# Layer norm, windowed and global attention, and routed experts, per batch

A Trainium2 kernel in raw Bass, and a series of changes to it. Each change is traced through the code, then its result is given.

The kernel handles four batches as one FIRST section, a BODY section for three passes and a LAST section, and every compute engine walks the same step list and picks out its own kinds. TensorE fills PSUM banks: score, max and projection tiles rotate through rings of three, attention sums go to bank 6, those of GLOBAL's second half to bank 7, and expert sums to bank 7. ScalarE turns each score tile into one of six `prob` slots with `Exp`, a `pv` step multiplies the slot into the bank of its sums, and `norm` copies the finished sums to SBUF. VectorE, the Pool engine and the sync queue do the reductions, products, stores and most of the loads. The counters `filled` and `emptied` per bank, and named ones such as `pv_done`, order the engines, with thresholds that grow with the batch index `b`.

## The inputs

The reference program's inputs, by name, type and shape:

~~~text
L0_attn_x: float32 [4, 1024, 128]
L0_attn_w_qkv: float32 [128, 384]
L0_attn_b_qkv: float32 [384]
L0_attn_w_out: float32 [128, 128]
L0_attn_b_out: float32 [128]
L0_ffn_gate_w: float32 [16, 128]
L0_ffn_gate_bias: float32 [16]
L0_ffn_Wg: float32 [16, 64, 128]
L0_ffn_Wu: float32 [16, 64, 128]
L0_ffn_Wd: float32 [16, 128, 64]
L0_ffn_Ws_g: float32 [128, 128]
L0_ffn_Ws_u: float32 [128, 128]
L0_ffn_Ws_d: float32 [128, 128]
~~~

## The kernel

This version passes the check below. Parts that the changes do not touch are left out, as marked.

~~~python
from contextlib import ExitStack
import concourse.bass as bass
from concourse import mybir
F32 = mybir.dt.float32
F32R = mybir.dt.float32r
F16 = mybir.dt.float16
BF16 = mybir.dt.bfloat16
ALU = mybir.AluOpType
ACT = mybir.ActivationFunctionType
AX_X = mybir.AxisListType.X
P = 128
B, S, D = 4, 1024, 128
H, HD = 16, 8
HG = H // 4
HEADS = (1, 2, 3, 0)
GLOBAL = HG - 1
WINDOW = 32
BLK = 32
NBLK = S // BLK
CH = 512
NCH = S // CH
TPC = CH // P
NT = S // P
BPC = CH // BLK
LOC = CH // (2 * BLK)
E, TOPK, NGRP, TOPG = 16, 4, 4, 2
I = 64
EP = E // 2
NUP = EP + 1
ROUTE_SCALE = 2.5
LN_EPS = 1e-5
Q_SCALE = float(HD) ** -0.5
QTR = 256
ATT, EXP = (0, 1, 2), (3, 4, 5)
ACC, Y = 6, 7
BANKS = 8
LAG_PV = 4
LAG_DOWN = 3
NPROB = 6
NHID = 5
NWT = 3
SPLIT_PAIR = 6
MAX_BEFORE = 1
MAX_BEHIND = 2
CTX0 = 26
CTX1 = 38
ROUTE_PARTS = 7
C32 = {"ident": 128, "vmask": HG * BLK, "eye32": BLK, "onerow": 1, "lower": NGRP * NGRP, "win": 2 * BLK, "win0": 2 * BLK}
C16 = {"q_a": HG * P, "q_b": HG * P, "k_a": HG * P, "k_b": HG * P, "negmax": P, "eye": P}
CBF = {"identb": 128, "win": CH, "win0": CH}
def fields(sizes):
    at, out = 0, {}
    for name, n in sizes.items():
        out[name] = (at, at + n)
        at += n
    return out, at
def global_tiles():
    return [(j, c, max(BLK * j, CH * c), CH * (c + 1) - max(BLK * j, CH * c))
            for c in range(NCH) for j in range(BPC * (c + 1))]
def global_max_tiles():
    return [(j, c, min(CH, BLK * (j + 1) - CH * c)) for j in range(NBLK) for c in range(j // BPC + 1)]
GT, GM = global_tiles(), global_max_tiles()
CUT = BPC
SCORES = [NBLK // LOC] * (HG - 1) + [len(GT)]
SCORES_BEFORE = [sum(SCORES[:g]) for g in range(HG + 1)]
MAXES = [NBLK // LOC] * (HG - 1) + [len(GM)]
COST = {"up": 1920, "down": 860, "q": 640, "k": 2688, "v": 350, "vn": 860, "qsel": 516, "ksel": 516,
# ... lines 68 to 70 left out
COLUMN = {"score": 0.54, "max": 0.9, "pv": 2.7}
PAUSES = {"pads": 10, "maxdone": 2500, "global0": 2500, "global1": 2500, "xT": 450, "q": 1547, "qk": 2600,
          "route": 450, "cwT": 1116, "out": 2, "z": 1750, "experts": 3, "second": 3, "routing": 3, "values": 3,
          "rest": 1275, "ctx": 5, "early": 2486}
def pause(name):
    return ("pause", PAUSES[name])
def cost(s):
    kind = s[0]
    if kind == "pause":
        return s[1]
    if kind in COLUMN and s[1] == GLOBAL:
        return 60 + (GM if kind == "max" else GT)[s[2]][-1] * COLUMN[kind]
    return COST.get(kind, 0)
def merged(a, b):
    at_a, at_b = sum(map(cost, a)) or 1, sum(map(cost, b)) or 1
    out, i, done_a, done_b = [], 0, 0, 0
    for step in a:
        while i < len(b) and (done_b + cost(b[i]) / 2) / at_b <= done_a / at_a:
            done_b += cost(b[i])
            out.append(b[i])
            i += 1
        out.append(step)
        done_a += cost(step)
    return out + b[i:]
WEIGHT_TILES = [("weights", kind, lo, min(lo + 4, NUP)) for kind in range(3) for lo in range(0, NUP, 4)]
def prepare_steps():
    return ([("xT", 0), ("xT", 1), pause("xT"), ("gate",)]
            + merged([pause("q"), ("q", 0), ("k", 0), ("q", 1), ("k", 1), pause("qk")] + heads_ready(0) + [pause("route")],
                     [pause("routing")] + [("route", i) for i in range(ROUTE_PARTS)]))
def value_steps():
    return [step for c in range(NCH) for step in [("vn", c)] + [("v", c, i) for i in range(4)]]
def heads_ready(g):
    maxes = [("max", g, n) for n in range(MAXES[g])]
    half = CUT if g == GLOBAL else MAXES[g] // 2
    return ([("qsel", g, c) for c in range(NCH)] + [("ksel", g, c) for c in range(NCH)] + [("pads", g), pause("pads")]
            + maxes[:half] + [("maxdone", g, 0), ("kpads", g)] + maxes[half:] + [("maxdone", g, 1)])
def operands(g):
    return [("qfull", g, c) for c in range(NCH)]
def run_steps(g, first=0, last=None):
    out, last = [], SCORES[g] if last is None else last
    for n in range(first, last + LAG_PV):
        if n < last:
            out.append(("score", g, n))
        if n >= first + LAG_PV:
            out.append(("pv", g, n - LAG_PV))
    return out
def expert_steps(c):
    out = []
    for t in range(NUP + LAG_DOWN):
        if 1 <= t <= NUP:
            out.append(("times", c, t - 1))
        if t < NUP:
            out.append(("up", c, t))
        if t >= LAG_DOWN:
            out.append(("down", c, t - LAG_DOWN))
    return out
def gate_steps(c):
    return [("z", c), pause("z"), ("z2", c)]
FIRST_EXPERTS = expert_steps(0) + gate_steps(0)
SPLIT = FIRST_EXPERTS.index(("up", 0, SPLIT_PAIR))
def output_steps():
    return [("ctx", 1, 0), pause("ctx"), ("ctx", 1, 1), ("proj", 0), ("mul", 0), ("proj", 1), ("mul", 1), ("outT", 0), ("outT", 1)]
def batch_steps(more):
    local = operands(0) + ([("stats",)] if more else [])
    for g in range(GLOBAL - 1):
        if more and g == 1:
            local += [("ln", 0), ("ln", 1)]
        local += merged(run_steps(g), heads_ready(g + 1) + [pause("maxdone")] + operands(g + 1)) + [("norm", g, 0)]
    ready = heads_ready(GLOBAL)
    cut = ready.index(("kpads", GLOBAL)) + 1
    local += merged(run_steps(GLOBAL - 1), ready[:cut] + [pause("global0")]) + [("norm", GLOBAL - 1, 0)]
    local += ready[cut:cut + MAX_BEFORE] + [("qfull", GLOBAL, 0)] + ready[cut + MAX_BEFORE:cut + MAX_BEFORE + MAX_BEHIND]
    local += merged(run_steps(GLOBAL, 0, CUT), ready[cut + MAX_BEFORE + MAX_BEHIND:] + [pause("global1"), ("qfull", GLOBAL, 1)])
    rest = run_steps(GLOBAL, CUT) + [("norm", GLOBAL, 1)]
    rest[CTX0:CTX0] = [("ctx", 0, 0)]
    rest[CTX1:CTX1] = [("ctx", 0, 1)]
    rest = [("norm", GLOBAL, 0), pause("rest")] + rest
    before = merged(local, FIRST_EXPERTS[SPLIT:] + [pause("second")] + expert_steps(1) + gate_steps(1))
    if more:
# ... lines 150 to 154 left out
class Section:
    def __init__(self, steps):
# ... lines 157 to 159 left out
        for s in steps:
# ... lines 161 to 164 left out
            if s[0] == "pv" and s[2] == 0:
                self.add(("acc", s[1], 0), ACC, 0)
            if s == ("pv", GLOBAL, CUT):
                self.add(("acc", GLOBAL, 1), Y, 0)
            if s[0] in ("pv", "down", "norm", "z", "z2", "ln", "stats", "pads", "kpads", "maxdone", "ctx", "route", "times",
                        "mul", "setup", "fill", "ones", "pause"):
                continue
            ahead = s[0] in ("qsel", "ksel", "max") and s[1] == 0
            ring = EXP if s[0] in ("up", "weights", "xT", "q", "k", "gate") or ahead else ATT
# ... lines 174 to 177 left out
    def add(self, tile, bank, signalled):
        self.place[tile] = (bank, self.fills[bank], self.empties[bank])
        self.fills[bank] += signalled
        self.empties[bank] += 1
FIRST = Section([("stats",), ("fill", 0), ("ln", 0), ("ln", 1), ("setup",), ("small",)]
                + merged(prepare_steps(), [("fill", 1)] + WEIGHT_TILES) + [("vbias",), ("ones",)]
                + [("cwT", c) for c in range(NCH)] + merged(value_steps(), FIRST_EXPERTS[:SPLIT]))
BODY = Section(batch_steps(True))
LAST = Section(batch_steps(False))
class At:
    def __init__(self, section, b):
        self.section, self.b, self.steps = section, b, section.steps
        self.next = 0 if section is FIRST else b + 1
    def of(self, step):
        return self.next if step in FIRST_EXPERTS[:SPLIT] else self.b
    def bank(self, tile):
        return self.section.place[tile][0]
    def filled(self, tile):
        bank, fills, _ = self.section.place[tile]
        if self.section is FIRST:
            return fills + 1
        return self.b * BODY.fills[bank] + (FIRST.fills[bank] + fills + 1)
    def free(self, tile):
        bank, _, empties = self.section.place[tile]
        if self.section is FIRST:
            return empties + 1
        return self.b * BODY.empties[bank] + (FIRST.empties[bank] + empties + 1)
    def taken(self, tile):
        return self.free(tile) + 1
def build(nc, x, w_qkv, b_qkv, w_out, b_out, gate_w, gate_bias, Wg, Wu, Wd, Ws_g, Ws_u, Ws_d,
          c32, c16, out):
    with ExitStack() as ctx:
        def sb(name, shape, dt=F32):
            return ctx.enter_context(nc.sbuf_tensor(name, shape, dt))
        def sem(name):
            return ctx.enter_context(nc.semaphore(name))
        banks = [ctx.enter_context(nc.psum_tensor(f"bank{i}", [P, CH], F32)) for i in range(BANKS)]
# ... lines 215 to 218 left out
        def const32(name):
            return k32[:, f32at[name][0]:f32at[name][1]]
        def const16(name, g=0):
            return k16[:, f16at[name][0] + g * P:f16at[name][0] + (g + 1) * P]
        def constbf(name):
            return kbf[:, bfat[name][0]:bfat[name][1]]
# ... lines 225 to 305 left out
        small_loaded = sem("small_loaded")
        weights_loaded = [sem(f"{name}_loaded") for name in ("gates", "ups", "downs")]
        fills_ready = sem("fills_ready")
        rec_ready = sem("rec_ready")
        small_ready = sem("small_ready")
        x_loaded = sem("x_loaded")
        xres_loaded = sem("xres_loaded")
        var_ready = sem("var_ready")
        pow_ready = sem("pow_ready")
        xn_ready = sem("xn_ready")
        xh_ready = sem("xh_ready")
        xl_ready = sem("xl_ready")
        lo_ready = sem("lo_ready")
        cw_ready = sem("cw_ready")
        qpad_ready = sem("qpad_ready")
        kpad_ready = sem("kpad_ready")
        max_ready = sem("max_ready")
        maxd_ready = sem("maxd_ready")
        pv_done = sem("pv_done")
        down_done = sem("down_done")
        tz_ready = sem("tz_ready")
        z2_ready = sem("z2_ready")
        ctx_ready = sem("ctx_ready")
        hid_ready = sem("hid_ready")
        tanh_ready = sem("tanh_ready")
        o_ready = sem("o_ready")
        stored = [sem(f"stored{c}") for c in range(NCH)]
        x_v = x.rearrange("b (t p) d -> b p t d", p=P)
        out_v = out.rearrange("b (t p) d -> b p t d", p=P)
        def chunk(c):
            return slice(CH * c, CH * (c + 1))
        def sections(eng, walk):
            walk(At(FIRST, 0))
            with eng.Fori(0, B - 1) as b:
                walk(At(BODY, b))
            walk(At(LAST, B - 1))
        def all_taken(eng, at, tiles, own=None):
            last = {at.bank(tile): tile for tile in tiles}
            for bank, tile in last.items():
                if bank != own:
                    eng.wait_ge(emptied[bank], at.taken(tile))
        block = ctx.enter_context(nc.Block())
        @block.sync
        def _(sp):
            sp.dma_start(xin[:], x_v[0]).then_inc(x_loaded, 16)
            sp.dma_start(wqkv[:], w_qkv).then_inc(wqkv_loaded, 16)
            for k, (w, ws) in enumerate(((Wg, Ws_g), (Wu, Ws_u))):
                sp.dma_start(stage[:, k, 0:EP, :], w.rearrange("(t e) i h -> (e i) t h", e=2)).then_inc(weights_loaded[k], 16)
                sp.dma_start(stage[:, k, EP, :], ws).then_inc(weights_loaded[k], 16)
            sp.dma_start(k16[:], c16).then_inc(k16_loaded, 16)
            sp.dma_start(stage[:, 2, 0:EP, :].rearrange("h t (e i) -> h (t e) i", e=2),
                         Wd.rearrange("e h i -> h e i")).then_inc(weights_loaded[2], 16)
            sp.dma_start(stage[:, 2, EP, :], Ws_d).then_inc(weights_loaded[2], 16)
            def of_batch(v, b):
                return v[b] if isinstance(b, int) else v[bass.ds(b, 1)].rearrange("a p t d -> p (a t) d")
            def batch(at):
                b = at.b
                if at.section is BODY:
                    sp.wait_ge(xl_ready, NCH * b + NCH)
                    sp.dma_start(xin[:], of_batch(x_v, b + 1)).then_inc(x_loaded, 16)
                for c in range(NCH):
                    sp.wait_ge(stored[c], 16 * b + 16)
                sp.dma_start(xres[:], of_batch(x_v, b)).then_inc(xres_loaded, 16)
                for c in range(NCH):
                    sp.wait_ge(emptied[at.bank(("outT", c))], at.taken(("outT", c)))
                    sp.dma_start(of_batch(out_v, b)[:, TPC * c:TPC * (c + 1), :], xres[:, TPC * c:TPC * (c + 1), :])\
                        .then_inc(stored[c], 16)
            with sp.Fori(0, B - 1) as b:
                batch(At(BODY, b))
            batch(At(LAST, B - 1))
            for c in range(NCH):
                sp.wait_ge(stored[c], 16 * (B + 1))
        @block.tensor
        def _(pe):
            def fill(at, tile):
                pe.wait_ge(emptied[at.bank(tile)], at.free(tile))
                return banks[at.bank(tile)]
            def done(at, tile, ins):
                ins.then_inc(filled[at.bank(tile)], 1)
            def parts3(ps, w_hi, w_lo, x_hi, x_lo):
                pe.matmul(ps[:], w_hi, x_hi, start=True, stop=False)
                pe.matmul(ps[:], w_lo, x_hi, start=False, stop=False)
                return pe.matmul(ps[:], w_hi, x_lo, start=False, stop=True)
            def walk(at):
                b, opened = at.b, set()
                for s in at.steps:
                    kind = s[0]
                    if kind == "weights":
                        if s[2] == 0:
                            pe.wait_ge(weights_loaded[s[1]], 2 * 16)
                        ps = fill(at, s)
                        for i in range(s[2], s[3]):
                            ins = pe.transpose(ps[:, P * (i - s[2]):P * (i - s[2] + 1)], stage[:, s[1], i, :], ident)
                        done(at, s, ins)
                    elif kind == "small":
                        pe.wait_ge(k32_loaded, 16)
                        pe.wait_ge(small_loaded, 5 * 16)
                        pe.wait_ge(small_ready, 1)
                        ps = fill(at, s)
                        pe.transpose(ps[:, 0:E + 4], vectors[:], ident[0:E + 4, 0:E + 4])
                        done(at, s, pe.matmul(ps[:, 32:32 + E], ones_row[:], gb_row[:], start=True, stop=True))
                    elif kind == "vbias":
                        all_taken(pe, at, [("small",)], at.bank(s))
                        ps = fill(at, s)
                        done(at, s, pe.matmul(ps[:, 0:1], wout[:], bv, start=True, stop=True))
                    elif kind == "xT":
                        c = s[1]
                        pe.wait_ge(xn_ready, at.next * NCH + (c + 1))
                        ps = fill(at, s)
                        for i in range(TPC):
                            ins = pe.transpose(ps[:, P * i:P * (i + 1)], xin[:, TPC * c + i, :], ident)
                        done(at, s, ins)
                    elif kind in ("q", "k"):
                        c, w = s[1], "qk".index(kind)
                        if kind == "q":
                            pe.wait_ge(xl_ready, at.next * NCH + (c + 1))
                            if at.section is FIRST and c == 0:
# ... lines 423 to 476 left out
                    elif kind == "max":
# ... lines 478 to 484 left out
                        ps = fill(at, s)
                        if g == GLOBAL:
                            j, c, cols = GM[n]
                            last = CH * c + cols == BLK * (j + 1)
                            ins = pe.matmul(ps[:, 0:cols], qpad[:, j, :, :], kall[:, g % 2, CH * c:CH * c + cols],
                                            start=True, stop=not last, skip_group_check=True)
                            if last:
                                ins = pe.matmul(ps[:, cols - BLK:cols], constbf("identb"), constbf("win")[:, BLK:2 * BLK],
                                                start=False, stop=True, skip_group_check=True)
                        else:
                            pe.matmul(ps[:], constbf("identb"), constbf("win0" if n == 0 else "win"), start=True, stop=False,
                                      skip_group_check=True)
                            for i in range(LOC):
                                j = LOC * n + i
                                lo = max(0, BLK * (j - 1))
                                cols = BLK * (j + 1) - lo
                                ins = pe.matmul(ps[:, 2 * BLK * (i + 1) - cols:2 * BLK * (i + 1)], qpad[:, j, :, :],
                                                kall[:, g % 2, lo:lo + cols], start=False, stop=(i == LOC - 1),
                                                skip_group_check=True)
                        done(at, s, ins)
                    elif kind == "score":
                        g, n = s[1], s[2]
                        if n == 0 and g != GLOBAL:
                            all_taken(pe, at, [("qfull", g, i) for i in range(NCH)], at.bank(s))
                        elif g == GLOBAL and n in (0, CUT):
                            all_taken(pe, at, [("qfull", g, int(n == CUT))], at.bank(s))
                        if n == 0:
                            pe.wait_ge(kpad_ready, b * HG + (g + 1))
                        ps = fill(at, s)
                        if g == GLOBAL:
                            j, c, q0, cols = GT[n]
                            diag = q0 == BLK * j
                            ins = pe.matmul(ps[:, 0:cols], kpad[:, g % 2, j, :, :], qall[:, g % 2, q0:q0 + cols],
                                            start=True, stop=not diag, skip_group_check=True)
                            if diag:
                                ins = pe.matmul(ps[:, 0:BLK], constbf("identb"), constbf("win")[:, 0:BLK],
                                                start=False, stop=True, skip_group_check=True)
                        else:
                            pe.matmul(ps[:], constbf("identb"), constbf("win"), start=True, stop=False,
                                      skip_group_check=True)
                            for i in range(LOC):
                                j = LOC * n + i
                                cols = min(2 * BLK, S - BLK * j)
                                ins = pe.matmul(ps[:, 2 * BLK * i:2 * BLK * i + cols], kpad[:, g % 2, j, :, :],
                                                qall[:, g % 2, BLK * j:BLK * j + cols], start=False, stop=(i == LOC - 1),
                                                skip_group_check=True)
                        done(at, s, ins)
                    elif kind == "pv":
                        g, n = s[1], s[2]
                        t = SCORES_BEFORE[g] + n
                        half = int(g == GLOBAL and n >= CUT)
                        sums = ("acc", g, half)
                        if n == CUT * half:
                            fill(at, sums)
                            opened = set()
                        acc = banks[at.bank(sums)]
                        tile = ("score", g, n)
                        pe.wait_ge(emptied[at.bank(tile)], at.taken(tile))
                        pieces = []
                        if g == GLOBAL:
                            j, c, q0, cols = GT[n]
                            spans = [(j, q0, 0, cols)]
                        else:
                            spans = [(j, BLK * j, 2 * BLK * (j - LOC * n), min(2 * BLK, S - BLK * j))
                                     for j in range(LOC * n, LOC * (n + 1))]
                        for j, q0, col, cols in spans:
                            q = q0
                            while q < q0 + cols:
                                to = min(q0 + cols, (q // QTR + 1) * QTR)
                                pieces.append((j, q // QTR, q, col + q - q0, to - q))
                                q = to
                        for j, qt, q, col, cols in pieces:
                            r, o = 64 * (qt % 2), QTR * (qt // 2 - half) + q % QTR
                            ins = pe.matmul(acc[r:r + 64, o:o + cols], vbd[:, j, HEADS[g], :], prob[:, t % NPROB, col:col + cols],
                                            start=r not in opened, stop=False, skip_group_check=True)
                            opened.add(r)
                        ins.then_inc(pv_done, 1)
                    elif kind == "proj":
                        c = s[1]
                        pe.wait_ge(ctx_ready, b * 2 * NCH + (2 * c + 2))
                        ps = fill(at, s)
                        done(at, s, pe.matmul(ps[:], wout[:], ctxT[:, chunk(c)], start=True, stop=True))
                    elif kind == "up":
                        c, t = s[1], s[2]
                        x_hi, x_lo = xh[:, chunk(c)], xl[:, chunk(c)]
                        first = c == 0 and t == 0
                        for x in ("gate", "up", "weight") if first else ("weight", "gate", "up"):
                            if x == "weight" and t < EP:
                                if first:
                                    all_taken(pe, at, [("cwT", i) for i in range(NCH)])
                                ps = fill(at, s + (x,))
                                done(at, s + (x,), pe.matmul(ps[:], pairsel[:, t, :], cwT[:, chunk(c)], start=True, stop=True))
                            elif x != "weight":
                                k = ("gate", "up").index(x)
                                ps = fill(at, s + (x,))
                                done(at, s + (x,), parts3(ps, up_hi[:, k, t, :], up_lo[:, k, t, :], x_hi, x_lo))
                    elif kind == "down":
                        c, t = s[1], s[2]
                        of = at.of(s)
                        i = NUP * c + t
                        if t == 0:
                            fill(at, ("y", c))
                        if t < EP:
                            pe.wait_ge(hid_ready, of * NCH * EP + (EP * c + t + 1))
                        else:
                            up = ("up", c, t, "up")
                            pe.wait_ge(emptied[at.bank(up)], at.taken(up))
                        pe.matmul(banks[Y][:], down_w[:, t, :], hid[:, i % NHID, :],
                                  start=(t == 0), stop=(t == NUP - 1)).then_inc(down_done, 1)
                    elif kind == "outT":
# ... lines 595 to 602 left out
        def _(act):
# ... lines 604 to 609 left out
            def walk(at):
                b = at.b
                for s in at.steps:
                    kind = s[0]
                    if kind == "setup":
                        act.wait_ge(k32_loaded, 16)
                        act.activation(constbf("identb"), ident, ACT.Copy)
                        for name, first in (("win", "win"), ("win0", "win0")):
                            tile = constbf(name).rearrange("p (j q) -> p j q", q=2 * BLK)
                            act.activation(tile[:, 1:LOC], const32("win").unsqueeze(1).broadcast_to([P, LOC - 1, 2 * BLK]), ACT.Copy)
                            act.activation(tile[:, 0], const32(first), ACT.Copy)
                        act.activation(repeat[:].rearrange("p i (a q) -> p i a q", a=4),
                                       ident.rearrange("p (i q) -> p i q", i=4).unsqueeze(2).broadcast_to([P, 4, 4, BLK]), ACT.Copy)
                        act.activation(pairsel[:].rearrange("p t (e i) -> p (t e) i", e=2),
                                       const32("eye32")[0:96, 0:E].unsqueeze(2).broadcast_to([96, E, I]), ACT.Copy, scale=0.5)\
                            .then_inc(consts_ready, 1)
                        continue
                    if kind == "ones":
                        act.wait_ge(k32_loaded, 16)
                        act.activation(vbd[:, :, :, BLK:2 * BLK].rearrange("p j g c -> p j (g) c"),
                                       vmask.unsqueeze(1).broadcast_to([P, NBLK, HG, BLK]), ACT.Copy).then_inc(consts_ready, 1)
                        continue
                    if kind == "weights":
                        k, lo, hi = s[1], s[2], s[3]
# ... lines 634 to 637 left out
                        else:
                            act.activation(down_w[:, lo:hi, :], tile, ACT.Copy, scale=0.5 if hi == NUP else 1.0)\
                                .then_inc(emptied[at.bank(s)], 1)
                        continue
                    if kind == "up":
                        c, t = s[1], s[2]
# ... lines 644 to 650 left out
                        if t < EP:
# ... lines 652 to 655 left out
                            act.activation(wrow[:, iw % NWT, :], banks[at.bank(weight)][:], ACT.Copy)\
                                .then_inc(emptied[at.bank(weight)], 1)
                        continue
                    if kind == "z":
                        c = s[1]
                        act.wait_ge(emptied[Y], at.taken(("z", c)))
                        act.activation(tz[:], z[:, chunk(c)], ACT.Tanh, scale=0.5).then_inc(tz_ready, 1)
                        continue
                    if kind == "norm":
                        g, c = s[1], s[2]
                        done = SCORES_BEFORE[g] + CUT if g == GLOBAL and c == 0 else SCORES_BEFORE[g + 1]
                        act.wait_ge(pv_done, b * SCORES_BEFORE[HG] + done)
                        acc, heads = banks[at.bank(("acc", g, c))], slice(32 * HEADS[g], 32 * HEADS[g] + 32)
                        for u in range(2):
                            for part, to in enumerate((ctxT, denT)):
                                r = 64 * u + 32 * part
                                if g == GLOBAL:
                                    q = CH * c + QTR * u
                                    ins = act.activation(to[heads, q:q + QTR], acc[r:r + 32, 0:QTR], ACT.Copy)
                                else:
                                    ins = act.activation(to[heads, :].rearrange("p (v u q) -> p u v q", u=2, q=QTR)[:, u],
                                                         acc[r:r + 32, :].rearrange("p (v q) -> p v q", q=QTR), ACT.Copy)
                        ins.then_inc(emptied[at.bank(("acc", g, c))], 1)
                        continue
                    if kind in ("vn", "cwT"):
                        act.wait_ge(filled[at.bank(s)], at.filled(s))
                        if kind == "vn":
                            act.activation(vn_hi[:], banks[at.bank(s)][:], ACT.Copy).then_inc(vn_hi_ready, 1)
                        else:
                            act.activation(cwT[0:E, chunk(s[1])], banks[at.bank(s)][0:E, :], ACT.Copy).then_inc(cw_hi_ready, 1)
                        continue
                    if kind not in ("xT", "q", "k", "gate", "qsel", "ksel", "qfull", "score", "proj"):
                        continue
                    ps, freed = banks[at.bank(s)], emptied[at.bank(s)]
                    act.wait_ge(filled[at.bank(s)], at.filled(s))
# ... lines 691 to 711 left out
                    elif kind == "score":
                        g, n = s[1], s[2]
                        t = SCORES_BEFORE[g] + n
                        cols = GT[n][3] if g == GLOBAL else CH
                        if t >= NPROB:
                            act.wait_ge(pv_done, b * SCORES_BEFORE[HG] + (t - NPROB + 1))
                        act.activation(prob[:, t % NPROB, 0:cols], ps[:, 0:cols], ACT.Exp).then_inc(freed, 1)
                    elif kind == "proj":
                        act.activation(sT[:, chunk(s[1])], ps[:], ACT.Identity, bias=bs[:], scale=0.5).then_inc(freed, 1)
            sections(act, walk)
        @block.vector
        def _(dve):
            def credits():
                for r in emptied:
                    dve.sem_inc(r, 1)
                for st in stored:
                    dve.sem_inc(st, 16)
                dve.memset(ones_row[:], 1.0).then_inc(small_ready, 1)
                dve.memset(qpad[:], 0.0)
            def setup():
                dve.wait_ge(wqkv_loaded, 16)
                dve.tensor_copy(wqk_hi[:], wqkv[:, 0:2 * D])
                dve.drain()
                dve.tensor_tensor(wqk_lo[:], wqkv[:, 0:2 * D], wqk_hi[:].bitcast(F32), ALU.subtract)\
                    .then_inc(small_ready, 1)
            def tt(out_, a, b_, op):
                return dve.tensor_tensor(out_, a, b_, op)
            def ts(out_, a, s1, s2, op0, op1=None):
                return dve.tensor_scalar(out_, a, s1, s2, op0, op1) if op1 else dve.tensor_scalar(out_, a, s1, s2, op0)
            def routing(part):
                def over(a, shape, axis):
                    return a.unsqueeze(axis).broadcast_to(shape)
                NG = [P, NT, NGRP, NGRP]
# ... lines 745 to 752 left out
                if part == 0:
# ... lines 754 to 757 left out
                    tt(flat[0], pairs[:, :, :, 0], pairs[:, :, :, 1], ALU.max)
                    tt(flat[1], pairs[:, :, :, 0], pairs[:, :, :, 1], ALU.min)
                    dve.drain()
                    tt(g2f[0], flat[0][:, :, 0], flat[0][:, :, 1], ALU.max)
                    tt(flat[2][:, :, 0], flat[0][:, :, 0], flat[0][:, :, 1], ALU.min)
                    tt(flat[2][:, :, 1], flat[1][:, :, 0], flat[1][:, :, 1], ALU.max)
                elif part == 1:
# ... lines 765 to 823 left out
            def walk(at):
# ... lines 825 to 827 left out
                for s in at.steps:
# ... lines 829 to 863 left out
                    elif kind in ("maxdone", "kpads"):
                        g = s[1]
                        if kind == "maxdone":
                            if g != GLOBAL or s[2] == 0:
                                continue
                            dve.drain()
                            tt(mxp[:, 0, BPC:NBLK], mxp[:, 0, BPC:NBLK], mxp[:, 1, BPC:NBLK], ALU.max).then_inc(max_ready, 1)
                            continue
                        all_taken(dve, at, [("ksel", g, i) for i in range(NCH)])
                        for h in range(4):
# ... lines 874 to 887 left out
                    elif kind == "ctx":
                        c, q = s[1], CH * s[1] + QTR * s[2]
                        sums = ("acc", GLOBAL, c)
                        dve.wait_ge(emptied[at.bank(sums)], at.taken(sums))
                        dve.reciprocal(denT[:, q:q + QTR], denT[:, q:q + QTR]).then_inc(rec_ready, 1)
                    elif kind == "z":
                        c = s[1]
# ... lines 895 to 917 left out
                    elif kind == "weights" and s[1] == 2:
                        continue
                    elif kind in ("weights", "small", "vbias", "vn", "v", "cwT", "max", "outT"):
                        ps, freed = banks[at.bank(s)], emptied[at.bank(s)]
# ... lines 922 to 945 left out
                        elif kind == "max":
                            g, n = s[1], s[2]
                            if g == GLOBAL:
                                j, c, cols = GM[n]
                                ins = dve.tensor_reduce(mxp[:, c, j:j + 1], ps[:, 0:cols], AX_X, ALU.max)
                            else:
                                ins = dve.tensor_reduce(mxp[:, 0, LOC * n:LOC * (n + 1)],
                                                        ps[:].rearrange("p (j q) -> p j q", q=2 * BLK), AX_X, ALU.max)
                            ins.then_inc(freed, 1)
# ... lines 955 to 961 left out
        def _(pool):
            def walk(at):
                b = at.b
                if at.section is FIRST:
                    pool.memset(half[:], -0.5)
                    pool.memset(pre[:], 0.0)
                    pool.memset(k96, 0.0).then_inc(fills_ready, 1)
                    pool.drain()
                for s in at.steps:
                    kind = s[0]
                    if kind == "stats":
                        pool.wait_ge(var_ready, at.next + 1)
                        pool.tensor_tensor(y0[:], ve[:], half[:], ALU.pow).then_inc(pow_ready, 1)
                    elif kind == "xT":
                        c = s[1]
                        pool.wait_ge(xh_ready, at.next * NCH + (c + 1))
                        pool.tensor_tensor(xl[:, chunk(c)], xT[:, chunk(c)], xh[:, chunk(c)].bitcast(F32), ALU.subtract)\
                            .then_inc(xl_ready, 1)
                    elif kind in ("q", "k"):
                        w, c = "qk".index(kind), s[1]
                        pool.wait_ge(emptied[at.bank(s)], at.taken(s))
                        pool.tensor_tensor(qkl[:, w, chunk(c)], qkf[:, w, :], qkh[:, w, chunk(c)], ALU.subtract)\
                            .then_inc(lo_ready, 1)
                    elif kind == "maxdone":
                        g, c = s[1], s[2]
                        if g == GLOBAL and c == 1:
                            pool.wait_ge(max_ready, b + 1)
                        else:
                            tile = ("max", g, CUT - 1 if g == GLOBAL else MAXES[g] // 2 * (c + 1) - 1)
                            pool.wait_ge(emptied[at.bank(tile)], at.taken(tile))
                        blocks = slice(BPC * c, BPC * (c + 1))
                        pool.tensor_tensor(maxd[:, blocks, :], mxp[:, 0, blocks].unsqueeze(2).broadcast_to([P, BPC, BLK]),
                                           const32("eye32").unsqueeze(1).broadcast_to([P, BPC, BLK]), ALU.mult)\
                            .then_inc(maxd_ready, 1)
                    elif kind == "times" and s[2] < EP:
                        c, t = s[1], s[2]
                        up, weight = ("up", c, t, "up"), ("up", c, t, "weight")
                        i, iw = NUP * c + t, EP * c + t
                        pool.wait_ge(emptied[at.bank(weight)], at.taken(weight))
                        pool.wait_ge(emptied[at.bank(up)], at.taken(up))
                        pool.tensor_tensor(hid[:, i % NHID, :], hid[:, i % NHID, :], wrow[:, iw % NWT, :], ALU.mult)\
                            .then_inc(hid_ready, 1)
                    elif kind == "ctx":
                        q = CH * s[1] + QTR * s[2]
                        pool.wait_ge(rec_ready, b * 2 * NCH + (2 * s[1] + s[2] + 1))
                        pool.tensor_tensor(ctxT[:, q:q + QTR], ctxT[:, q:q + QTR], denT[:, q:q + QTR], ALU.mult)\
                            .then_inc(ctx_ready, 1)
                    elif kind == "mul":
                        c = s[1]
                        pool.wait_ge(z2_ready, b * NCH + (c + 1))
                        pool.wait_ge(emptied[at.bank(("proj", c))], at.taken(("proj", c)))
                        pool.tensor_tensor(sT[:, chunk(c)], sT[:, chunk(c)], z[:, chunk(c)], ALU.mult).then_inc(o_ready, 1)
            sections(pool, walk)
_INS = ["L0_attn_x", "L0_attn_w_qkv", "L0_attn_b_qkv", "L0_attn_w_out", "L0_attn_b_out", "L0_ffn_gate_w",
        "L0_ffn_gate_bias", "L0_ffn_Wg", "L0_ffn_Wu", "L0_ffn_Wd", "L0_ffn_Ws_g", "L0_ffn_Ws_u", "L0_ffn_Ws_d"]
_OUTS = [((B, S, D), "float32")]
def constants():
# ... lines 1019 to 1021 left out
    f32 = {
        "ident": rows == cols,
        "vmask": np.tile(head == np.arange(BLK)[None, :] // HD, (1, HG)),
# ... lines 1025 to 1027 left out
    f32 |= {
        "lower": np.tile((np.arange(NGRP)[None, :] < np.arange(NGRP)[:, None]).reshape(1, -1), (P, 1)),
    }
    feature_head, dim = rows // HD, rows % HD
    def select(g, groups):
        out = np.zeros((P, P), bool)
        for part in groups:
            out |= cols == (feature_head - 4 * g) * BLK + part * HD + dim
        return out & (feature_head // 4 == g)
# ... lines 1037 to 1043 left out
    def packed(parts, sizes, dtype):
        return np.concatenate([np.asarray(parts[n]).astype(dtype) for n in sizes], 1)
    return {"c32": packed(f32, C32, np.float32),
            "c16": packed(f16, C16, np.float16)}
def kernel(**inputs):
# ... lines 1049 to 1054 left out
    for name, a in [(n, _np.ascontiguousarray(inputs[n])) for n in _INS] + list(constants().items()):
        arrays[f"in_{name}_dram"] = a
        args.append(nc.dram_tensor(f"in_{name}_dram", a.shape, _mybir.dt.from_np(a.dtype), kind="ExternalInput").ap())
    for i, (shape, dtype) in enumerate(_OUTS):
        dt = _mybir.dt.from_np(_np.dtype(dtype))
        args.append(nc.dram_tensor(f"out_{i}_dram", shape, dt, kind="ExternalOutput").ap())
# ... lines 1061 to 1065 left out
~~~

## The check

Each version is built for the chip and then run in the instruction-level simulator with its race detector on. The run must end, and the outputs must be finite and agree with the reference within bounds. A version can fail by a data race (a PSUM bank conflict among them), a semaphore race, a deadlock, NaN or inf, wrong values, a read of memory that it has not written, or a refusal by the build. The simulator fills memory that was never written with NaN and refuses most reads of bytes that still belong to an earlier tile.

## Change 1, to the kernel above

~~~diff
--- before.py
+++ after.py
@@ -1,3 +1,4 @@
+import itertools
 from contextlib import ExitStack
 import concourse.bass as bass
 from concourse import mybir
@@ -336,7 +337,7 @@
             return slice(CH * c, CH * (c + 1))
         def sections(eng, walk):
             walk(At(FIRST, 0))
-            with eng.Fori(0, B - 1) as b:
+            for b in range(B - 1):
                 walk(At(BODY, b))
             walk(At(LAST, B - 1))
         def all_taken(eng, at, tiles, own=None):
@@ -386,6 +387,15 @@
                 pe.matmul(ps[:], w_hi, x_hi, start=True, stop=False)
                 pe.matmul(ps[:], w_lo, x_hi, start=False, stop=False)
                 return pe.matmul(ps[:], w_hi, x_lo, start=False, stop=True)
+            def quarters(t, spans):
+                out = []
+                for j, q0, col, cols in spans:
+                    q = q0
+                    while q < q0 + cols:
+                        to = min(q0 + cols, (q // QTR + 1) * QTR)
+                        out.append((t, j, q // QTR, q, col + q - q0, to - q))
+                        q = to
+                return out
             def walk(at):
                 b, opened = at.b, set()
                 for s in at.steps:
@@ -538,27 +548,24 @@
                             fill(at, sums)
                             opened = set()
                         acc = banks[at.bank(sums)]
+                        if g == GLOBAL:
+                            j, c, q0, cols = GT[n]
+                            pieces = quarters(SCORES_BEFORE[g] + n, [(j, q0, 0, cols)])
+                        elif n % 2 == 0:
+                            continue
+                        else:
+                            pair = [quarters(SCORES_BEFORE[g] + m,
+                                             [(j, BLK * j, 2 * BLK * (j - LOC * m), min(2 * BLK, S - BLK * j))
+                                              for j in range(LOC * m, LOC * (m + 1))]) for m in (n - 1, n)]
+                            pieces = [piece for both in itertools.zip_longest(*pair) for piece in both if piece]
                         tile = ("score", g, n)
                         pe.wait_ge(emptied[at.bank(tile)], at.taken(tile))
-                        pieces = []
-                        if g == GLOBAL:
-                            j, c, q0, cols = GT[n]
-                            spans = [(j, q0, 0, cols)]
-                        else:
-                            spans = [(j, BLK * j, 2 * BLK * (j - LOC * n), min(2 * BLK, S - BLK * j))
-                                     for j in range(LOC * n, LOC * (n + 1))]
-                        for j, q0, col, cols in spans:
-                            q = q0
-                            while q < q0 + cols:
-                                to = min(q0 + cols, (q // QTR + 1) * QTR)
-                                pieces.append((j, q // QTR, q, col + q - q0, to - q))
-                                q = to
-                        for j, qt, q, col, cols in pieces:
+                        for t, j, qt, q, col, cols in pieces:
                             r, o = 64 * (qt % 2), QTR * (qt // 2 - half) + q % QTR
                             ins = pe.matmul(acc[r:r + 64, o:o + cols], vbd[:, j, HEADS[g], :], prob[:, t % NPROB, col:col + cols],
                                             start=r not in opened, stop=False, skip_group_check=True)
                             opened.add(r)
-                        ins.then_inc(pv_done, 1)
+                        ins.then_inc(pv_done, 1 if g == GLOBAL else 2)
                     elif kind == "proj":
                         c = s[1]
                         pe.wait_ge(ctx_ready, b * 2 * NCH + (2 * c + 2))
~~~

The change unrolls the batch loop in `sections` in Python and makes each odd local `pv` step issue the interleaved matmuls of two score tiles, raising `pv_done` by 2. Two things are to be checked: whether the single wait on `("score", g, n)` covers the `Exp` writes of both `prob` slots, and whether `pv_done` reaches each count awaited by `score` and `norm` without a cycle of waits.

`Exp` runs on ScalarE in step order and raises `freed` once per tile. The paired step at n = 1 waits for tile 1 and the one at n = 3 for tile 3. The Trainium skill (PSUM — Partial Sum Buffer) states that ScalarE's queue is strict FIFO and that an attached increment fires on completion, so tile n's release stands behind tile n - 1's `Exp` too. The two `t` are adjacent, hence two different slots of six. `fill(at, sums)` and the reset of `opened` still run at n = 0, ahead of `continue`, so the first matmul issued on each `r` still carries `start`.

A local group adds 2 + 2 = 4 and GLOBAL adds 48, matching `SCORES_BEFORE` = 0, 4, 8, 12, 60, so `norm` finds its 4, 8, 12, 28 and 60. A `score` waits for t - 5: t = 7 needs 2 of group 0's 4, and t = 11 needs 6 of the 8 before group 2. GLOBAL tile n needs n + 7, while TensorE issued at least n + 8 or 12 before that tile. Each awaited `pv` precedes that score and waits on earlier `Exp`s and, at n = 0 or `CUT`, on a release of the bank of sums that the change leaves as it was, so no circle forms. The Python loop feeds b = 0, 1, 2 into the same formulas.

Verdict: it passes the check.

Result: the version passed the check.

## Change 2, on top of change 1

~~~diff
--- before.py
+++ after.py
@@ -371,7 +371,7 @@
                     sp.wait_ge(emptied[at.bank(("outT", c))], at.taken(("outT", c)))
                     sp.dma_start(of_batch(out_v, b)[:, TPC * c:TPC * (c + 1), :], xres[:, TPC * c:TPC * (c + 1), :])\
                         .then_inc(stored[c], 16)
-            with sp.Fori(0, B - 1) as b:
+            for b in range(B - 1):
                 batch(At(BODY, b))
             batch(At(LAST, B - 1))
             for c in range(NCH):
@@ -541,7 +541,6 @@
                         done(at, s, ins)
                     elif kind == "pv":
                         g, n = s[1], s[2]
-                        t = SCORES_BEFORE[g] + n
                         half = int(g == GLOBAL and n >= CUT)
                         sums = ("acc", g, half)
                         if n == CUT * half:
~~~

The change turns the output engine's `sp.Fori` into a Python loop and drops the assignment of `t` at the head of the `pv` branch. Two things are to be checked: whether `of_batch` yields the same `x_v` and `out_v` slices for an integer `b` as for a register, and whether each `prob[:, t % NPROB]` takes its `t` from the tuple in `pieces`.

`x_v` and `out_v` are "b p t d" views, 128 by 8 by 128 per batch. The register path takes `v[bass.ds(b, 1)]`, one batch, and folds its leading 1 with "a p t d -> p (a t) d". The integer path takes `v[b]`, which is the same 128 by 8 by 128 elements in the same order. With b = 0, 1, 2 the loop loads `x_v` 1, 2, 3 into `xin` and stores `out_v` 0, 1, 2. The waits 2b + 2 on `xl_ready` and 16b + 16 on `stored` are the same sums with an integer in them, and LAST with b = 3 takes this path already. The slices agree.

`quarters` puts its argument first in each tuple: `SCORES_BEFORE[g] + n` for GLOBAL, `SCORES_BEFORE[g] + m` for m in (n - 1, n) otherwise. `for t, j, qt, q, col, cols in pieces` binds `t` before the matmul is built. Group 1 at n = 1 thus reads slots 4 and 5, where the `Exp`s of its tiles 0 and 1 wrote. The lines between the head and that loop do not read the `t` of `walk`, and an even local step leaves by `continue` without reading `t`.

Verdict: it passes the check.

Result: the version passed the check.

## Change 3, on top of change 1

~~~diff
--- before.py
+++ after.py
@@ -337,7 +337,7 @@
             return slice(CH * c, CH * (c + 1))
         def sections(eng, walk):
             walk(At(FIRST, 0))
-            for b in range(B - 1):
+            with eng.Fori(0, B - 1) as b:
                 walk(At(BODY, b))
             walk(At(LAST, B - 1))
         def all_taken(eng, at, tiles, own=None):
@@ -541,7 +541,6 @@
                         done(at, s, ins)
                     elif kind == "pv":
                         g, n = s[1], s[2]
-                        t = SCORES_BEFORE[g] + n
                         half = int(g == GLOBAL and n >= CUT)
                         sums = ("acc", g, half)
                         if n == CUT * half:
~~~

The change restores `eng.Fori` in `sections` and drops the assignment of `t` at the head of the `pv` branch, keeping the paired `pv` steps. Two things are to be checked: whether `pv_done` advances by `SCORES_BEFORE[HG]` per iteration, as the waits scaled by `b` require, and whether every read of `t` in the `pv` branch follows its binding by the loop over `pieces`.

The loop body holds three local groups with `pv` steps n = 0 to 3. The even ones leave by `continue` while the body is built; n = 1 and n = 3 add 2 each, so the groups give 12. `GT` has 16 + 32 = 48 tiles, and each GLOBAL step adds 1. The sum is 60, which is `SCORES_BEFORE[HG]`, so b full passes leave `pv_done` at 60b, the base of the waits in `score` and `norm`. Inside a pass a count of c covers tiles 0 to c - 1, since the increment rides on the pair's last matmul and the Trainium skill (TensorE: Matmul & The Clock Gate) has MATMULs complete in program order. `opened` is reset at n = 0 and n = `CUT`, so the start flags fixed in the body fit every pass.

Between the head of the branch and the loop, `half`, `sums`, `acc`, both forms of `pieces`, `tile` and its wait are formed from `g` and `n`. `for t, j, qt, q, col, cols in pieces` then binds `t`, and `prob[:, t % NPROB, col:col + cols]` inside it is the only read. The closing `then_inc` tests `g`. Every read follows its binding.

Verdict: it passes the check.

Result: the version passed the check.

## Change 4, to the kernel above

This one passes the check and is taken as given; a later change starts from it.

~~~diff
--- before.py
+++ after.py
@@ -386,6 +386,15 @@
                 pe.matmul(ps[:], w_hi, x_hi, start=True, stop=False)
                 pe.matmul(ps[:], w_lo, x_hi, start=False, stop=False)
                 return pe.matmul(ps[:], w_hi, x_lo, start=False, stop=True)
+            def quarters(t, spans):
+                out = []
+                for j, q0, col, cols in spans:
+                    q = q0
+                    while q < q0 + cols:
+                        to = min(q0 + cols, (q // QTR + 1) * QTR)
+                        out.append((t, j, q // QTR, q, col + q - q0, to - q))
+                        q = to
+                return out
             def walk(at):
                 b, opened = at.b, set()
                 for s in at.steps:
~~~

## Change 5, on top of change 4

~~~diff
--- before.py
+++ after.py
@@ -1,3 +1,4 @@
+import itertools
 from contextlib import ExitStack
 import concourse.bass as bass
 from concourse import mybir
@@ -540,7 +541,6 @@
                         done(at, s, ins)
                     elif kind == "pv":
                         g, n = s[1], s[2]
-                        t = SCORES_BEFORE[g] + n
                         half = int(g == GLOBAL and n >= CUT)
                         sums = ("acc", g, half)
                         if n == CUT * half:
@@ -567,7 +567,7 @@
                             ins = pe.matmul(acc[r:r + 64, o:o + cols], vbd[:, j, HEADS[g], :], prob[:, t % NPROB, col:col + cols],
                                             start=r not in opened, stop=False, skip_group_check=True)
                             opened.add(r)
-                        ins.then_inc(pv_done, 1)
+                        ins.then_inc(pv_done, 1 if g == GLOBAL else 2)
                     elif kind == "proj":
                         c = s[1]
                         pe.wait_ge(ctx_ready, b * 2 * NCH + (2 * c + 2))
~~~

The change imports `itertools`, drops the assignment of `t` in the `pv` branch and raises `pv_done` by 2 on each local `pv` step. Two things are to be checked: whether `t` in `prob[:, t % NPROB]` is bound to `SCORES_BEFORE[g] + n` at every `pv` step, and whether `pv_done` equals the number of finished score tiles that `score` and `norm` wait for.

`pieces.append((j, q // QTR, q, col + q - q0, to - q))` still makes five-field tuples, and `for j, qt, q, col, cols in pieces` binds no `t`. The printed branches bind it at `c, t = s[1], s[2]` under `up` and `down`, from 0 to 8. So `prob[:, t % NPROB]` follows the `t` that an earlier step left, which is a fault.

All four `pv` steps of a local group run, and each now adds 2: 8 per group where `SCORES_BEFORE` counts 4. In batch 0 group 2's `norm` waits for 12, which group 1's second `pv` step reaches (8 + 4). TensorE may still be in group 2's step n = 1, whose block 15 puts queries 512 to 543 into `acc[0:64, 256:288]`, while ScalarE copies `acc[0:32, :]`. Both touch quadrant 0 of bank 6 unordered, a collision by the Trainium skill (PSUM — Partial Sum Buffer).

Ahead of the norms of groups 0 and 1 stand `qfull` tiles on which ScalarE also waits; `ready[:cut]` has none. A wrong slot in a local group by itself alters sums that are compared after the run, and the GLOBAL run's slot reuse lies behind this `norm`, so the bank fault can be met first.

Verdict: it fails with a data race.

Result: the version failed with a data race.

~~~text
PsumBankConflict: PSUM bank conflict (core 0): Activation READ(bank6) and the earlier PE WRITE(bank6) both use PSUM bank 6, partitions 0-31, and nothing orders them: the earlier instruction is PE instruction #577 and engine Activation is only synchronized with PE instructions through #565. Two engines may not access one 2048-byte PSUM bank within the same 32-partition quadrant at the same time, reads included and whether or not their bytes overlap (here partitions 0-63 on PE and 0-31 on Activation): the bank is one single-ported RAM per partition and the hardware does not arbitrate. On trn2 the NEFF runs to completion and NRT reports TRAINIUM_NC_ERROR_TYPE_PSUM_COLLISION (NRT_EXEC_COMPLETED_WITH_ERR, code 1004), a colliding read can return corrupted data and a colliding Activation or DVE write is mostly dropped; measured for every pairing of a PE write, an Activation read or write and a DVE read or write in one block, clean across quadrants and across banks. Order the two with a semaphore wait, or put them on different banks. (neuron-cc's scheduler fences such pairs, in a pass concourse does not run; Tile serializes the accesses to each PSUM bank.)
[cut]
~~~

## Change 6, to the kernel above

~~~diff
--- before.py
+++ after.py
@@ -1,3 +1,4 @@
+import itertools
 from contextlib import ExitStack
 import concourse.bass as bass
 from concourse import mybir
@@ -531,7 +532,6 @@
                         done(at, s, ins)
                     elif kind == "pv":
                         g, n = s[1], s[2]
-                        t = SCORES_BEFORE[g] + n
                         half = int(g == GLOBAL and n >= CUT)
                         sums = ("acc", g, half)
                         if n == CUT * half:
~~~

The change imports `itertools` and removes the assignment of `t` at the head of the `pv` branch of the tensor block. Two things are to be checked: whether `t` is bound in `walk` whenever a `pv` matmul is built, and whether `prob[:, t % NPROB]` names the slot that the `Exp` of `("score", g, n)` filled.

`for j, qt, q, col, cols in pieces` has no `t` among its targets. The printed branches of the tensor `walk` that bind it are `up` and `down`, at `c, t = s[1], s[2]`, and `merged` mixes those steps with the attention steps. A `pv` matmul therefore takes the `t` that an earlier step left, 0 to 8, which does not advance with n.

Tile n of GLOBAL has score index 12 + n, so its `Exp` fills slot n % 6. For n = 2 and 3 TensorE issues `score` n + 4, then `pv` n, then `score` n + 5. The `Exp` of tile 7 has index 19 and writes 288 columns of slot 1. It waits for `pv_done` at 60b + 14, which covers `pv` 0 and 1, and for the fill of `score` 7, which stands behind `pv` 2 but ahead of `pv` 3. `pv` 3 belongs in slot 3. With `t` left at 1 or 7 it reads slot 1 instead, starting with 160 columns for block 3, while that `Exp` overwrites them. `pv` 3's own wait names tile 3 only. No line orders the read and the write.

Verdict: it fails with a data race.

Result: the version failed with a data race.

~~~text
RaceCondition: Single-core race (core 0)
WRITE(stage) without proper synchronization with prior op READ(stage) which is PE instruction #671, but this WRITE is only synchronized with PE instructions through #670.
Prior Instruction I-1264 :  PE Matmult wait:S[bank1_emptied]>=R[PE_tmp_1157] out=[dt.float32@bank6_set+96:[[512, 64], [1, 160]]] in=[dt.float32@stage_set+512:[[3456, 128], [1, 160]], dt.float32@vbd_set+768:[[8192, 128], [1, 64]]] start_tensor_calc=False stop_tensor_calc=False tile_size=(128, 64) tile_position=(0, 0) 
Current Instruction I-3394 : ACT Activation wait:S[pv_done]>=R[Activation_tmp_3391] out=[dt.float32@stage_set+512:[[3456, 128], [1, 288]]] in=[dt.float32@bank0_set:[[512, 128], [1, 288]], 0, 1, 0] func=ActivationFunctionType.Exp  update:S[bank0_emptied]++1
  Fil
~~~
